# A change to a kernel

A Trainium2 kernel in raw Bass. Each change is traced through the code before it is run; then its result is given, and at the end why.

## The inputs

The reference program's inputs, by name, type and shape:

~~~text
L0_attn_a_hidden_states: float32 [2, 1024, 128]
L0_attn_a_norm_w: float32 [128]
L0_attn_a_W_in: float32 [128, 512]
L0_attn_a_conv_w: float32 [256, 1, 4]
L0_attn_a_W_x: float32 [256, 96]
L0_attn_a_W_dt: float32 [64, 256]
L0_attn_a_b_dt: float32 [256]
L0_attn_a_A_log: float32 [256, 16]
L0_attn_a_D_param: float32 [256]
L0_attn_a_W_out: float32 [256, 128]
L0_attn_b_W_query: float32 [128, 128]
L0_attn_b_W_key: float32 [128, 128]
L0_attn_b_W_value: float32 [128, 128]
L0_ffn_W1: float32 [128, 512]
L0_ffn_b1: float32 [512]
L0_ffn_quantum_phases: float32 [512]
L0_ffn_quantum_weights_real: float32 [512]
L0_ffn_quantum_weights_imag: float32 [512]
L0_ffn_W2: float32 [512, 128]
L0_ffn_b2: float32 [128]
~~~

## The kernel

This version passes the check below. Parts that the changes do not touch are left out, as marked.

~~~python
from contextlib import ExitStack
import numpy as np
import concourse.bass as bass
from concourse import mybir
ALU = mybir.AluOpType
ACT = mybir.ActivationFunctionType
AX_X = mybir.AxisListType.X
F32 = mybir.dt.float32
BF16 = mybir.dt.bfloat16
P = 128
BATCH, SEQ, D = 2, 1024, 128
TILES = SEQ // P
E, NST, RANK, KCONV = 256, 16, 64, 4
EH = E // P
F = 512
FC = F // P
CH = 512
NCH = SEQ // CH
TPC = CH // P
B_ROWS, C_ROWS, LOW_ROWS = (0, 64, 96), 32, 96
SLOTS = 4
STEPS = NST * EH
NPT = 4
# ... lines 24 to 41 left out
ALONE = (
    [("x_in", 0)] + convolved(0, 0) + [("taps", 0), ("x_out", 0, 1), ("x_out", 0, 0), ("softplus_tables", 0)]
    + [("norm_rest", 0), ("xdb", 0), ("xdb_out", 0), ("dt", 0, 0), ("dt", 0, 1), ("softplus", 0)]
    + [("b3_high", 0), ("b3_rest", 0), ("b3_mid", 0), ("b3_low", 0), ("du", 0)]
)
BESIDE = [
# ... lines 48 to 56 left out
    [("softplus", 1), ("norm", 1, 5), ("b3_rest", 1), ("turn", 3), ("x", 2, 0, 0)],
    [("du", 1), ("b3_mid", 1), ("turned", 3), ("x", 2, 0, 1)],
# ... lines 59 to 69 left out
    [("xdb_out", 3), ("b3_high", 2), ("dt", 2, 0), ("dt", 2, 1)],
    [("dt", 3, 0), ("b3_rest", 2)],
    [("softplus", 2), ("b3_mid", 2)],
    [("b3_low", 2)],
    [("z", 2, 0), ("z", 2, 1), ("b3_high", 3)],
    outs("z", 2) + [("z", 3, 0), ("du", 2)],
    [("z", 3, 1), ("half_turn", 0)],
    outs("z", 3) + [("half_turned", 0)],
    [],
    [],
]
HALVES = [("norm2", 0, 0), ("norm2", 0, 1), ("norm3", 0, 0), ("norm3", 0, 1), ("norm4", 0, 0), ("norm2", 1, 0),
          ("norm2", 1, 1), ("norm4", 0, 1), ("norm3", 1, 0), ("norm3", 1, 1), ("norm4", 1, 0), ("norm4", 1, 1)]
GROUPS = [h for h in HALVES if h[0] != "norm3"]
ROOTS_FIRST = 5
HT = TILES // 2
KEY = (4, 7, 10, 14, 17, 21, 24, 27)
PROJECT = 20
Y_OF_U = ((2, 3), (2, 3), (6, 9), (3, 7))
def key_tile_at(m, after):
    return KEY.index(m - after) if m - after in KEY else None
MIDWAY = {17: [("x", 3, 1, 1)], 24: [("dt", 3, 1)]}
NORM_PARTS = 3
for _p in range(NORM_PARTS):
    BESIDE[24].append(("half_norm", 0, _p))
def side_use(step):
    name, k = step[:2]
    if name == "half_turn":
        return [("half", k, 1)]
    if name in ("turn", "xdb"):
        return [(name, k, 1)]
    if name == "x_in":
        return [("x1", k, 1)]
    if name in ("z", "dt") or name == "x" and step[3] == 0:
        return [(f"{name}{step[2]}", k, 1)]
    return []
SIDE_USES = (
    sum((side_use(s) for s in TURN_FIRST + ALONE), [])
    + sum((side_use(s) for n in range(NST + 4) for s in MIDWAY.get(n, []) + BESIDE[n]), []) + [("out", 0, 1)]
    + sum((side_use(s) for n in range(NST + 4, 2 * NST) for s in MIDWAY.get(n, []) + BESIDE[n]), []) + [("out", 1, 1)]
    + [("half", 1, 1), ("half", 2, 1), ("qkv", (0, 0), 3), ("half", 3, 1), ("qkv", (0, 1), 3), ("out", 2, 1),
       ("half", 4, 1), ("half", 5, 1), ("out", 3, 1), ("half", 6, 1), ("half", 7, 1),
       ("half", 8, 1), ("qkv", (1, 0), 3), ("half", 9, 1), ("qkv", (1, 1), 3), ("half", 10, 1), ("half", 11, 1)]
# ... lines 113 to 118 stand in the diff
    for _i in range(_n):
        _bank = FIXED.get((_s, _b), SIDE + (BANK[-1] - SIDE + 1) % 3 if BANK else SIDE)
        BEFORE.append(len(BANK) - BANK[::-1].index(_bank) if _bank in BANK else 0)
        BANK.append(_bank)
    DONE[_s, _b] = len(BANK)
def build(nc, hidden, norm_w, w_in, conv_w, w_x, w_dt, b_dt, a_log, d_param, w_out,
          w_q, w_k, w_v, w1, b1, phases, q_real, q_imag, w2, b2, out):
    with ExitStack() as ctx:
        def sb(name, shape, dt=F32):
            return ctx.enter_context(nc.sbuf_tensor(name, shape, dt))
        def sem(name):
            return ctx.enter_context(nc.semaphore(name))
        x_tok = sb("x_tok", [P, BATCH * TILES, D])
# ... lines 132 to 138 stand in the diff
        w1_sb = sb("w1_sb", [P, F])
        w2_sb = sb("w2_sb", [P, FC, D])
        wq_sb = sb("wq_sb", [P, D])
        wk_sb = sb("wk_sb", [P, D])
        wv_sb = sb("wv_sb", [P, D])
        normw_sb = sb("normw_sb", [P, 1])
        wconv = sb("wconv", [P, KCONV, E])
        bdt_sb = sb("bdt_sb", [P, EH])
        dpar_sb = sb("dpar_sb", [P, EH])
        a_sb = sb("a_sb", [P, EH, NST])
        b1_sb = sb("b1_sb", [P, FC])
        theta = sb("theta", [P, FC])
        wr_sb = sb("wr_sb", [P, FC])
        wi_sb = sb("wi_sb", [P, FC])
        b2_sb = sb("b2_sb", [P, D])
        rho = sb("rho", [P, FC])
        rho_turns = sb("rho_turns", [P, FC])
        b1_turns = sb("b1_turns", [P, FC])
        to_whole = sb("to_whole", [P, 1])
        trig = sb("trig", [P, 8, FC])
# ... lines 159 to 169 stand in the diff
        var_ln = sb("var_ln", [P, TILES])
        minus_half = sb("minus_half", [P, TILES])
        minus_one = sb("minus_one", [P, TILES])
        shift = sb("shift", [P, TILES])
        rstd = sb("rstd", [P, TILES])
        rstd2 = sb("rstd2", [P, TILES])
        one_rstd = sb("one_rstd", [P, TILES])
        minus_mean_rstd = sb("minus_mean_rstd", [P, TILES])
        u = sb("u", [P, BATCH, EH, SEQ])
        zs = sb("zs", [P, BATCH, EH, SEQ])
        delta = sb("delta", [P, BATCH, EH, SEQ])
        du = sb("du", [P, BATCH, EH, SEQ])
        xdb = sb("xdb", [P, SEQ])
        ebuf = sb("ebuf", [P, SEQ])
        sbuf_ = sb("sbuf_", [P, EH, SEQ])
        s2buf = sb("s2buf", [P, EH, SEQ])
# ... lines 186 to 192 stand in the diff
        rsum = sb("rsum", [P, 2])
        mx = sb("mx", [P, 2])
# ... lines 195 to 200 stand in the diff
        part = whole
        jbuf, sn, act_sb = as_slots(zs[:, 0, :, :]), as_slots(delta[:, 0, :, :]), as_slots(u[:, 0, :, :])
        pm = jbuf[:, :, :].rearrange("p (a s) t -> p a (s t)", a=2)
        pT = sn[:, :, :].rearrange("p (a s) (i d) -> p a (s i) d", a=2, d=P)
        vt = ebuf[:, :].rearrange("p (i d) -> p i d", d=D)
        def qT(b):
            return du[:, b, 0, :]
        def kT(b):
            return du[:, b, 1, :]
        bc_dram = nc.dram_tensor("bc_scratch", [BATCH, 2 * NST, SEQ], F32, kind="Internal").ap()
        ps = ctx.enter_context(nc.psum_tensor("ps", [P, 8, CH], F32))
        x_loaded = [sem(f"x_loaded{b}") for b in range(BATCH)]
        mamba_w_loaded = sem("mamba_w_loaded")
        x_rest_loaded = sem("x_rest_loaded")
        win_loaded = sem("win_loaded")
        wx_loaded = sem("wx_loaded")
        conv_w_loaded = sem("conv_w_loaded")
        taps_loaded = sem("taps_loaded")
        theta_loaded = sem("theta_loaded")
        sel_made = sem("sel_made")
        convolved_alone = sem("convolved_alone")
        small_w_loaded = sem("small_w_loaded")
        late_w_loaded = sem("late_w_loaded")
        consts_made = sem("consts_made")
        wproj_ready = sem("wproj_ready")
        wdt_cleared = sem("wdt_cleared")
        pool_chain = sem("pool_chain")
        act_chain = sem("act_chain")
        dve_chain = sem("dve_chain")
        win_scaled = sem("win_scaled")
        diag_ready = sem("diag_ready")
        trig_args = sem("trig_args")
        trig_done = sem("trig_done")
        a_exp = sem("a_exp")
        a_ready = sem("a_ready")
        side_filled = sem("side_filled")
        side_copied = sem("side_copied")
        xn_ready = sem("xn_ready")
        x1_ready = sem("x1_ready")
        x1_scales = sem("x1_scales")
        mamba_added = sem("mamba_added")
        var_ready = sem("var_ready")
        root_ready = sem("root_ready")
        wconv_ready = sem("wconv_ready")
        u_ready = sem("u_ready")
        z_ready = sem("z_ready")
        b3_high = sem("b3_high")
        b3_rest_ready = sem("b3_rest_ready")
        b3_mid_ready = sem("b3_mid_ready")
        b3_ready = sem("b3_ready")
        du_ready = sem("du_ready")
        c_stored = sem("c_stored")
        c_loaded = sem("c_loaded")
        dA_ready = sem("dA_ready")
        B_ready = sem("B_ready")
        dbu_ready = sem("dbu_ready")
        b_loaded = sem("b_loaded")
        pool_dbu_ready = sem("pool_dbu_ready")
        h_ready = sem("h_ready")
        prod_ready = sem("prod_ready")
        y_added = sem("y_added")
        y2_ready = sem("y2_ready")
        hid_in_psum = sem("hid_in_psum")
        part_ready = sem("part_ready")
        turns_ready = sem("turns_ready")
        whole_ready = sem("whole_ready")
        sin_ready = sem("sin_ready")
        q_ready = sem("q_ready")
        act_ready = sem("act_ready")
        act_used = sem("act_used")
        out_read = sem("out_read")
        scores_ready = sem("scores_ready")
        mx_ready = sem("mx_ready")
        negm_ready = sem("negm_ready")
        probs_ready = sem("probs_ready")
        rinv_ready = sem("rinv_ready")
        pT_in_psum = sem("pT_in_psum")
        pT_low = sem("pT_low")
        pT_high = sem("pT_high")
        attn_out = sem("attn_out")
        attn_added = sem("attn_added")
        x_final = sem("x_final")
        stored = sem("stored")
        class Chain:
            def __init__(self, eng, s):
                self.eng, self.s, self.n = eng, s, 0
            def add(self, ins):
                ins.then_inc(self.s, 1)
                self.n += 1
            def wait(self):
                self.eng.wait_ge(self.s, self.n)
            def link(self, ins):
                self.add(ins)
                self.wait()
        def is0(v):
            return isinstance(v, int) and v == 0
        x_dram = hidden.rearrange("b (t p) d -> b p t d", p=P)
        out_dram = out.rearrange("b (t p) d -> b p t d", p=P)
        def x_of(b):
            return x_tok[:, b * TILES:(b + 1) * TILES, :]
        def half_of(b, h):
            return x_of(b)[:, h * HT:(h + 1) * HT, :]
        def flat(ap):
            return ap.rearrange("p a t -> p (a t)")
        def cols(k):
            return slice(k % NCH * CH, (k % NCH + 1) * CH)
        def b3_full(k):
            return xdb[:, cols(k)]
        def xT_of(b):
            return xnT[:, b, KCONV - 1:]
        def turned_out(i):
            last = max([-1] + [j for j in range(i) if HALVES[j][2] == HALVES[i][2]])
            return DONE["half", last] if last >= 0 else DONE["turn", NCH + HALVES[i][2]]
        win_v = win_sb[:, :].rearrange("k (s p c) -> k s c p", s=2, c=EH)
        wconv_v = wconv[:, :, :].rearrange("k j (p c) -> k j c p", c=EH)
        wdt_v = wdt_sb[:, :].rearrange("k (p c) -> k c p", c=EH)
        w1_v = w1_sb[:, :].rearrange("k (p c) -> k c p", c=FC)
        convw_v = convw_sb.rearrange("q (p c k) -> q k c p", c=EH, k=KCONV)
        N_WIN, N_SMALL, N_MAMBA, N_LATE = 2, 3, 1 + RANK // NST, 9
        block = ctx.enter_context(nc.Block())
        @block.sync
        def _(sp):
            sp.dma_start(half_of(0, 0), x_dram[0][:, 0:HT, :]).then_inc(x_loaded[0], 16)
            sp.dma_start(theta[:, :], phases.rearrange("(p c) -> p c", c=FC)).then_inc(theta_loaded, 16)
            sp.dma_start(normw_sb[:, :], norm_w.rearrange("(p o) -> p o", o=1)).then_inc(win_loaded, 16)
            sp.dma_start(win_sb[:, :], w_in).then_inc(win_loaded, 16)
            sp.dma_start(convw_sb, conv_w.rearrange("e o k -> (e o k)").partition_broadcast(P)).then_inc(conv_w_loaded, 16)
            sp.dma_start(wx_sb[:, :, :], w_x.rearrange("(p c) r -> p c r", c=EH)).then_inc(wx_loaded, 16)
            sp.dma_start(a_sb[:, :, :], a_log.rearrange("(p c) n -> p c n", c=EH)).then_inc(small_w_loaded, 16)
            sp.dma_start(bdt_sb[:, :], b_dt.rearrange("(p c) -> p c", c=EH)).then_inc(small_w_loaded, 16)
            sp.dma_start(dpar_sb[:, :], d_param.rearrange("(p c) -> p c", c=EH)).then_inc(small_w_loaded, 16)
            sp.dma_start(taps[:, :, :], conv_w.rearrange("(p c) o k -> p c (o k)", c=EH)).then_inc(taps_loaded, 16)
            sp.dma_start(half_of(0, 1), x_dram[0][:, HT:, :]).then_inc(x_rest_loaded, 16)
            sp.wait_ge(wdt_cleared, 1)
            for j in range(RANK // NST):
                sp.dma_start(wdt_sb[32 * j + NST:32 * (j + 1), :], w_dt[j * NST:(j + 1) * NST, :]).then_inc(mamba_w_loaded, 16)
            sp.dma_start(wout_sb[:, :, :], w_out.rearrange("(p c) d -> p c d", c=EH)).then_inc(mamba_w_loaded, 16)
            sp.dma_start(x_of(1), x_dram[1]).then_inc(x_loaded[1], 16)
            for dst, src in ((b1_sb, b1), (wr_sb, q_real), (wi_sb, q_imag)):
                sp.dma_start(dst[:, :], src.rearrange("(p c) -> p c", c=FC)).then_inc(late_w_loaded, 16)
            sp.dma_start(b2_sb[:, :], b2.partition_broadcast(P)).then_inc(late_w_loaded, 16)
            sp.dma_start(w1_sb[:, :], w1).then_inc(late_w_loaded, 16)
            sp.dma_start(w2_sb[:, :, :], w2.rearrange("(p c) d -> p c d", c=FC)).then_inc(late_w_loaded, 16)
            for dst, src in ((wq_sb, w_q), (wk_sb, w_k), (wv_sb, w_v)):
                sp.dma_start(dst[:, :], src).then_inc(late_w_loaded, 16)
            for q in range(BATCH * NCH):
                b, c = q // NCH, q % NCH
                sp.wait_ge(side_copied, DONE["xdb", q])
                sp.dma_start(bc_dram[b, NST:, c * CH:(c + 1) * CH], xdb[C_ROWS:C_ROWS + NST, cols(q)]).then_inc(c_stored, 16)
                sp.dma_start(bc_dram[b, 0:NST, c * CH:(c + 1) * CH], xdb[0:NST, cols(q)]).then_inc(c_stored, 16)
                sp.wait_ge(c_stored, 32 * (q + 1))
# ... lines 352 to 360 stand in the diff
                    sp.dma_start(c_all[:, 2 * g:2 * g + 2, :], src).then_inc(c_loaded, 16)
                    sp.wait_ge(c_loaded, 16 * (q * NST // 2 + g + 1))
            finals = [g for g in GROUPS if g[0] == "norm4"]
            for i, (_, b, h) in enumerate(finals):
                sp.wait_ge(x_final, i + 1)
                sp.dma_start(out_dram[b][:, h * HT:(h + 1) * HT, :], half_of(b, h)).then_inc(stored, 16)
            sp.wait_ge(stored, 16 * len(finals))
        @block.gpsimd
        def _(pool):
            chain = Chain(pool, pool_chain)
            g = nc.gpsimd
            g.memset(to_whole[:, :], ROUND).then_inc(pool_chain, 1)
            chain.n += 1
            chain.link(g.memset(ident[:, :], 0.0))
            g.affine_select(out=ident[:, :], in_=ident[:, :], compare_op=ALU.not_equal, fill=1.0, base=0,
                            pattern=[[-1, P]], channel_multiplier=1).then_inc(consts_made, 1)
            chain.link(g.memset(minus_half[:, :], -0.5))
            chain.link(g.memset(minus_one[:, :], -1.0))
            g.memset(wdt_sb[:, :], 0.0).then_inc(wdt_cleared, 1)
            def selected(row):
                return ident[:, row:row + NST]
            pool.wait_ge(consts_made, 1)
            g.tensor_tensor(sel[:, :], selected(B_ROWS[0]), selected(B_ROWS[1]), ALU.add).then_inc(sel_made, 1)
            pool.wait_ge(sel_made, 1)
            g.tensor_tensor(sel[:, :], sel[:, :], selected(B_ROWS[2]), ALU.add).then_inc(sel_made, 1)
            pool.wait_ge(sel_made, 2)
            g.tensor_copy(bsel[:, :, :], sel[:, :].unsqueeze(2).to_broadcast([P, NST, P])).then_inc(consts_made, 1)
            def root(n):
                if n < ROOTS_FIRST:
                    lo, hi = ((0, HT), (HT, TILES), (0, TILES), (0, TILES), (0, TILES))[n]
                    src, dst = (var_ln, rstd) if n in (2, 4) else (var_eps, rstd2)
                else:
                    h = HALVES[n - ROOTS_FIRST][2]
                    lo, hi, src, dst = h * HT, (h + 1) * HT, var_eps, rstd
                pool.wait_ge(var_ready, n + 1)
                g.tensor_tensor(dst[:, lo:hi], src[:, lo:hi], minus_half[:, lo:hi], ALU.pow).then_inc(root_ready, 1)
            def normalise(i):
                _, b, h = HALVES[i]
                lo, hi = h * HT, (h + 1) * HT
                root(ROOTS_FIRST + i)
                pool.wait_ge(root_ready, ROOTS_FIRST + i + 1)
                chain.link(g.tensor_tensor(shift[:, lo:hi], mv[:, lo:hi, 0], rstd[:, lo:hi], ALU.mult))
                chain.link(g.tensor_tensor(shift[:, lo:hi], shift[:, lo:hi], minus_one[:, lo:hi], ALU.mult))
                pool.wait_ge(side_filled, turned_out(i))
                for t in range(lo, hi):
                    ins = g.tensor_scalar(xn[:, t, :], x_of(b)[:, t, :], rstd[:, t:t + 1], shift[:, t:t + 1], ALU.mult, ALU.add)
                ins.then_inc(xn_ready, 1)
            root(0)
            pool.wait_ge(wx_loaded, 16)
            for row in B_ROWS:
                g.tensor_copy(wproj[:, :, row:row + NST], wx_sb[:, :, RANK:RANK + NST])
            g.tensor_copy(wproj[:, :, C_ROWS:C_ROWS + NST], wx_sb[:, :, RANK + NST:])
            for j in range(RANK // NST):
                ins = g.tensor_copy(wproj[:, :, 32 * j + NST:32 * (j + 1)], wx_sb[:, :, j * NST:(j + 1) * NST])
            ins.then_inc(wproj_ready, 1)
            root(1)
            root(2)
            def products(q, i, r):
                k = i * (2 * NPT) + (q * STEPS + 2 * r)
                c_row = flat(c_all[:, bass.ds(i * NPT + r, 1), :])
                for h in range(EH):
                    if h == 0 and r % 2 == 0:
                        pool.wait_ge(c_loaded, i * 32 + (16 * (q * NST // 2 + r // 2 + 1)))
                    pool.wait_ge(h_ready, k + (h + 1))
                    if not (q == 0 and is0(i) and r < 2):
                        pool.wait_ge(y_added, k + (h + 1 - SLOTS))
                    if not isinstance(i, int):
# ... lines 428 to 438 stand in the diff
                    root(k)
                elif name == "half_norm" and args[0] == NORM_PARTS - 1:
                    normalise(k)
                elif name == "du" and k >= NCH:
                    delta_u(k)
            def delta_u(k):
                b = k // NCH
                pool.wait_ge(side_copied, DONE["dt1", k])
                g.tensor_tensor(du[:, b, :, cols(k)], delta[:, b, :, cols(k)], u[:, b, :, cols(k)], ALU.mult).then_inc(du_ready, 1)
            def beside(n):
                for st in BESIDE[n]:
                    step(*st)
            for q in range(NCH):
                for n in range(NST):
                    products(q, n // NPT, n % NPT)
                    beside(NST * q + n)
            root(ROOTS_FIRST + 1)
            normalise(2)
            normalise(3)
            for m in range(2 * NST):
                products(NCH + m // NST, m % NST // NPT, m % NPT)
                if m == 5:
                    delta_u(NCH + 1)
                if m == 23:
                    normalise(4)
                elif m == 28:
                    normalise(5)
            root(ROOTS_FIRST + 6)
            normalise(7)
            root(ROOTS_FIRST + 8)
            root(ROOTS_FIRST + 9)
            normalise(10)
            root(ROOTS_FIRST + 11)
        @block.scalar
        def _(act):
            chain = Chain(act, act_chain)
            s = nc.scalar
            def exp_tables():
                s.preload_act_table_set("natural_log_exp_and_others")
            def softplus_tables():
                s.preload_act_table_set("softplus")
            def silu_sin_tables():
                s.preload_act_table_set("silu_and_others")
            def copy_out(use, dsts, bias=None, func=None, uses=1, first=0):
                for t, dst in enumerate(dsts):
                    w = FIRST[use] + first + t
                    act.wait_ge(side_filled, w + 1)
                    src = ps[:, BANK[w], :]
                    if func is not None and bias is None:
                        s.activation(dst, src, func).then_inc(side_copied, 1)
                    elif func is not None:
                        s.activation(dst, src, func, bias=bias).then_inc(side_copied, 1)
                    else:
                        s.copy(dst, src).then_inc(side_copied, uses)
            def halves(ap):
                return [ap[:, t * CH:(t + 1) * CH] for t in range(2)]
# ... lines 495 to 497 left out
            def step(name, k, *args):
# ... lines 499 to 503 left out
                elif name in ("x_out", "z_out"):
                    h = args[0]
                    if (name, k, h) == ("x_out", 0, 1):
                        act.wait_ge(convolved_alone, KCONV)
# ... lines 508 to 538 left out
                elif name == "b3_mid" and k:
                    act.wait_ge(b3_rest_ready, k + 1)
                    s.copy(b3[B_ROWS[1]:, b, cols(k)], b3_rest[B_ROWS[1]:, :]).then_inc(b3_mid_ready, 1)
# ... lines 542 to 553 left out
            def decays(q, i, r):
                b, c = q // NCH, q % NCH
                k = i * (2 * NPT) + (q * STEPS + 2 * r)
                for h in range(EH):
                    if not (q == 0 and is0(i) and r == 0):
                        act.wait_ge(h_ready, k + (h - 1))
                    s.activation(ps[:, DA + h, :], delta[:, b, h, c * CH:(c + 1) * CH], ACT.Exp,
                                 scale=a_sb[:, h, bass.ds(i * NPT + r, 1)]).then_inc(dA_ready, 1)
                    if c == 0 and not (is0(i) and r == 0):
                        sl = (2 * r + h - 2) % SLOTS
                        s.copy(state[:, bass.ds(i * (2 * NPT) + (2 * r + h - 2), 1)], hs[:, sl, CH - 1:CH])
            def last_states(q):
                for j in range(STEPS - 2, STEPS):
                    act.wait_ge(h_ready, q * STEPS + j + 1)
                    chain.add(s.copy(state[:, j:j + 1], hs[:, j % SLOTS, CH - 1:CH]))
            def mamba_out(q):
                copy_out(("out", q), [y2[:, 0, :]])
            def ffn(groups, aside):
                units = [FC * g_ + f for g_ in groups for f in range(FC)]
                late = {0: (1, 4), 2: (1,), 6: ()}[groups[0]]
                def turns(U):
                    act.wait_ge(hid_in_psum, U + 1)
                    s.activation(turn[:, U % SLOTS, :], ps[:, UP[(U - units[0]) % 3], :], ACT.Identity, bias=b1_turns[:, U % FC:U % FC + 1],
                                 scale=TENTH_TURN).then_inc(turns_ready, 1)
                def whole_turns(U):
                    act.wait_ge(turns_ready, U + 1)
                    s.activation(whole[:, U % SLOTS, :], turn[:, U % SLOTS, :], ACT.Identity, bias=to_whole[:, :]).then_inc(whole_ready, 1)
                def sine(U):
                    act.wait_ge(part_ready, U + 1)
                    s.activation(sn[:, U % SLOTS, :], part[:, U % SLOTS, :], ACT.Sin, scale=-2 * PI_LO).then_inc(sin_ready, 1)
# ... lines 584 to 627 left out
            for q in range(NCH):
                act.wait_ge(du_ready, q + 1)
                for n in range(NST):
                    decays(q, n // NPT, n % NPT)
# ... lines 632 to 645 left out
            act.wait_ge(q_ready, 2 * FC)
            for m in range(2 * NST):
# ... lines 648 to 650 left out
                decays(q, n // NPT, n % NPT)
# ... lines 652 to 711 left out
        def _(dve):
# ... lines 713 to 719 left out
            def twice_normed(lo, hi):
                chain.wait()
                v_.tensor_scalar(var_eps[:, lo:hi], mv[:, lo:hi, 1], 1.0 + RMS_EPS, RMS_EPS * LN_EPS, ALU.mult, ALU.add).then_inc(var_ready, 1)
# ... lines 723 to 739 left out
            def normalise(b, dst, scale, lo, hi, signal, every):
                for t in range(lo, hi):
                    ins = v_.tensor_scalar(dst[:, t, :], x_of(b)[:, t, :], mv[:, t, 0:1], scale[:, t:t + 1],
                                           ALU.subtract, ALU.mult)
# ... lines 744 to 753 left out
            def norm_step(b, p):
# ... lines 755 to 759 left out
                elif p == 5:
# ... lines 761 to 764 left out
                    v_.scalar_tensor_tensor(minus_mean_rstd[:, :], mv[:, :, 0], -1.0, rstd[:, :], ALU.mult, ALU.mult).then_inc(x1_scales, 1)
# ... lines 766 to 768 left out
            def step(name, k, *args):
# ... lines 770 to 772 left out
                elif name == "taps":
                    taps_alone()
                elif name == "norm_rest":
                    norm_rest()
                elif name == "coef":
                    coefficients()
                elif name == "half_norm":
                    half_norm(k, args)
                elif name == "x1" and k:
                    dve.wait_ge(x1_scales, k + 1)
                    for t in range(TILES):
                        ins = v_.tensor_scalar(x_of(k)[:, t, :], x_of(k)[:, t, :], one_rstd[:, t:t + 1], minus_mean_rstd[:, t:t + 1],
                                               ALU.mult, ALU.add)
                    ins.then_inc(x1_ready, 1)
                elif name == "b3_high" and k == 0:
                    dve.wait_ge(side_copied, DONE["xdb", k])
                    v_.tensor_copy(b3[:, b, cols(k)], b3_full(k)).then_inc(b3_high, 1)
                elif name == "b3_mid" and k == 0:
                    dve.wait_ge(b3_rest_ready, k + 1)
                    v_.tensor_copy(b3[B_ROWS[1]:, b, cols(k)], b3_rest[B_ROWS[1]:, :]).then_inc(b3_mid_ready, 1)
                elif name == "b3_rest":
                    dve.wait_ge(b3_high, k + 1)
                    if k:
                        dve.wait_ge(b3_ready, k)
                    low = slice(B_ROWS[1], P)
                    v_.tensor_tensor(b3_rest[low, :], b3_full(k)[low, :], b3[low, b, cols(k)], ALU.subtract).then_inc(b3_rest_ready, 1)
                elif name == "b3_low":
                    dve.wait_ge(b3_mid_ready, k + 1)
                    low = b3[LOW_ROWS:, b, cols(k)]
                    v_.tensor_tensor(low, b3_rest[LOW_ROWS:, :], low, ALU.subtract).then_inc(b3_ready, 1)
                elif name == "du" and k < NCH:
                    if k:
                        dve.wait_ge(side_copied, DONE["dt1", k])
                        v_.tensor_tensor(du[:, b, :, cols(k)], delta[:, b, :, cols(k)], u[:, b, :, cols(k)], ALU.mult).then_inc(du_ready, 1)
                        return
                    for h in range(EH):
                        dve.wait_ge(side_copied, DONE[f"dt{h}", k])
                        ins = v_.tensor_tensor(du[:, b, h, cols(k)], delta[:, b, h, cols(k)], u[:, b, h, cols(k)], ALU.mult)
                    ins.then_inc(du_ready, 1)
            def beside(n):
                for st in BESIDE[n]:
                    step(*st)
            def drive(q, i, r):
                b, c = q // NCH, q % NCH
                for h in range(EH):
                    if h == 0:
# ... lines 819 to 835 stand in the diff
                    if not (q == 0 and is0(i) and r < 2):
                        dve.wait_ge(prod_ready, k + (h + 1 - SLOTS))
                    initial = 0.0 if c == 0 else state[:, bass.ds(i * (2 * NPT) + (2 * r + h), 1)]
                    v_.tensor_tensor_scan(hs[:, sl, :], ps[:, DA + h, :], dbu[:, sl, :], initial, ALU.mult, ALU.add)\
                        .then_inc(h_ready, 1)
            def first_drive(q):
                dve.wait_ge(du_ready, q + 1)
                drive(q, 0, 0)
            def scan_state(q, i, r):
                first = (q, i, r) == (0, 0, 0)
                if first:
                    scan(q, i, r)
                if not (isinstance(i, int) and i * NPT + r == NST - 1):
                    drive(q, i + (r + 1) // NPT, (r + 1) % NPT)
                if q % NCH and i * NPT + r == 1:
                    gate(q - 1)
                if not first:
                    scan(q, i, r)
            def gate(q):
                b, c = q // NCH, q % NCH
                dve.wait_ge(y_added, STEPS * (q + 1))
                dve.wait_ge(z_ready, b + 1)
                for h in range(EH):
                    v_.tensor_tensor(y2[:, h, :], ps[:, YY + h, :], zs[:, b, h, c * CH:(c + 1) * CH], ALU.mult).then_inc(y2_ready, 1)
            def add_mamba(q):
                b, c = q // NCH, q % NCH
                dve.wait_ge(x1_ready, b + 1)
                xs = flat(x_of(b)[:, TPC * c:TPC * (c + 1), :])
                if q % NCH:
                    dve.wait_ge(side_filled, DONE["out", q])
                    src = ps[:, BANK[FIRST["out", q]], :]
                else:
                    dve.wait_ge(side_copied, DONE["out", q])
                    src = y2[:, 0, :]
                v_.tensor_tensor(xs, src, xs, ALU.add).then_inc(mamba_added, 1)
                dve.wait_ge(mamba_added, q + 1)
            def half_normalise(i):
                _, b, h = HALVES[i]
                root_known(ROOTS_FIRST + i)
                dve.wait_ge(xn_ready, 2 * BATCH + i)
                dve.wait_ge(side_filled, turned_out(i))
                normalise(b, xn, rstd, h * HT, (h + 1) * HT, xn_ready, HT)
            def ffn(groups, aside):
                units = [FC * g_ + f for g_ in groups for f in range(FC)]
                def minus_part(U):
                    sl = U % SLOTS
# ... lines 882 to 884 left out
                def quantum(U):
                    sl, f = U % SLOTS, U % FC
                    dve.wait_ge(sin_ready, U + 1)
                    if U >= SLOTS:
                        dve.wait_ge(act_used, U - SLOTS + 1)
                    v_.scalar_tensor_tensor(act_sb[:, sl, :], sn[:, sl, :], coef[:, f:f + 1], ps[:, UP[(U - units[0]) % 3], :], ALU.mult, ALU.add)\
                        .then_inc(q_ready, 1)
                def relu(U):
                    sl, f = U % SLOTS, U % FC
                    dve.wait_ge(q_ready, U + 1)
                    v_.tensor_scalar(act_sb[:, sl, :], act_sb[:, sl, :], b1_sb[:, f:f + 1], 0.0, ALU.add, ALU.max).then_inc(act_ready, 1)
                def add_out(g_):
                    norm, b, h = GROUPS[g_]
                    dve.wait_ge(act_used, FC * (g_ + 1))
# ... lines 899 to 906 left out
                for n in range(n_units + lag):
# ... lines 908 to 919 left out
                    if n >= lag and units[n - lag] % FC == FC - 1:
                        add_out(units[n - lag] // FC)
            def row_max(J, par, bank):
# ... lines 923 to 925 left out
                v_.tensor_scalar(negm[:, par:par + 1], mx[:, par:par + 1], -QK, None, ALU.mult).then_inc(negm_ready, 1)
# ... lines 927 to 931 left out
            def add_attention(J, par, bank):
# ... lines 933 to 935 left out
                v_.scalar_tensor_tensor(xs, ps[:, bank, 0:D], rinv[:, par:par + 1], xs, ALU.mult, ALU.add).then_inc(attn_added, 1)
            v_.memset(xnT[:, :, 0:KCONV - 1], 0.0)
# ... lines 938 to 942 left out
            chain.link(v_.tensor_scalar(kk, theta[:, :], INV_2PI, ROUND, ALU.mult, ALU.add))
            chain.link(v_.tensor_scalar(kk, kk, ROUND, None, ALU.subtract))
            chain.link(v_.scalar_tensor_tensor(r, kk, -C1, theta[:, :], ALU.mult, ALU.add))
            chain.link(v_.scalar_tensor_tensor(r, kk, -C2, r, ALU.mult, ALU.add))
            chain.link(v_.scalar_tensor_tensor(rho[:, :], kk, -C3, r, ALU.mult, ALU.add))
# ... lines 948 to 950 left out
            v_.tensor_scalar(win_sb[:, :], win_sb[:, :], normw_sb[:, :], None, ALU.mult).then_inc(win_scaled, 1)
            dve.wait_ge(conv_w_loaded, 16)
            dve.wait_ge(win_scaled, 1)
            def scaled_taps(h):
                for tap in range(KCONV):
                    v_.tensor_tensor(wconv_v[:, tap, h, :], win_v[:, 0, h, :], convw_v[:, tap, h, :], ALU.mult).then_inc(wconv_ready, 1)
            scaled_taps(0)
            chain.link(v_.tensor_scalar(kk, rho[:, :], np.pi / 2, None, ALU.add))
            chain.link(v_.tensor_scalar(r, kk, np.pi, -TWO_PI, ALU.is_gt, ALU.mult))
            chain.link(v_.tensor_tensor(kk, kk, r, ALU.add))
            chain.add(v_.tensor_scalar(rho_turns[:, :], rho[:, :], INV_2PI, None, ALU.mult))
            chain.add(v_.tensor_scalar(trig[:, 0, :], rho[:, :], PI_LO, -PI_LO, ALU.min, ALU.max))
            v_.tensor_scalar(trig[:, 1, :], kk, PI_LO, -PI_LO, ALU.min, ALU.max).then_inc(trig_args, 1)
            dve.wait_ge(a_exp, 1)
            v_.tensor_scalar(a_sb[:, :, :], a_sb[:, :, :], -1.0, None, ALU.mult).then_inc(a_ready, 1)
            def taps_alone():
                dve.wait_ge(taps_loaded, 16)
                dve.wait_ge(side_filled, DONE["x1", 0])
                src, dst = ps[:, BANK[FIRST["x1", 0]], :], u[:, 0, 1, 0:CH]
                v_.tensor_scalar(dst, src, taps[:, 1, KCONV - 1:KCONV], None, ALU.mult).then_inc(convolved_alone, 1)
                for d in range(1, KCONV):
                    dve.wait_ge(convolved_alone, d)
                    v_.scalar_tensor_tensor(dst[:, d:], src[:, :CH - d], taps[:, 1, KCONV - 1 - d:KCONV - d], dst[:, d:],
                                            ALU.mult, ALU.add).then_inc(convolved_alone, 1)
            def norm_rest():
# ... lines 976 to 985 left out
                for h in range(EH):
                    v_.tensor_scalar(diag_d[:, h, :], ident[:, :], dpar_sb[:, h:h + 1], None, ALU.mult).then_inc(diag_ready, 1)
            def coefficients():
                dve.wait_ge(late_w_loaded, 16 * N_LATE)
                dve.wait_ge(trig_done, 1)
                chain.link(v_.tensor_tensor(trig[:, 6, :], trig[:, 5, :], wr_sb[:, :], ALU.mult))
                chain.link(v_.tensor_tensor(trig[:, 7, :], trig[:, 4, :], wi_sb[:, :], ALU.mult))
                chain.link(v_.tensor_tensor(trig[:, 6, :], trig[:, 6, :], trig[:, 7, :], ALU.add))
                chain.link(v_.tensor_tensor(trig[:, 6, :], trig[:, 6, :], wi_sb[:, :], ALU.mult))
                chain.link(v_.tensor_scalar(coef[:, :], trig[:, 6, :], 0.1, None, ALU.mult))
                chain.link(v_.scalar_tensor_tensor(b1_turns[:, :], b1_sb[:, :], TENTH_TURN, rho_turns[:, :], ALU.mult, ALU.add))
# ... lines 997 to 999 left out
            for q in range(NCH):
                for n in range(NST):
                    scan_state(q, n // NPT, n % NPT)
# ... lines 1003 to 1007 left out
            def aside(n, j):
                if (n, j) == (4, 1):
                    step("b3_rest", 2 * NCH - 1)
# ... lines 1011 to 1024 left out
            for m in range(2 * NST):
                q, n = NCH + m // NST, m % NST
                scan_state(q, n // NPT, n % NPT)
# ... lines 1028 to 1098 left out
        def _(pe):
# ... lines 1100 to 1112 left out
            def step(name, k, *args):
# ... lines 1114 to 1126 left out
                elif name == "x":
                    h, part = args
                    use = (f"x{h}", k)
                    if (k, h, part) == (1, 1, 0):
                        pe.wait_ge(wconv_ready, EH * KCONV)
# ... lines 1132 to 1134 left out
                    for tap in (2 * part, 2 * part + 1):
                        if k == 0 and h == 0:
                            pe.wait_ge(wconv_ready, tap + 1)
                        ins = mm(ps[:, bank, :], wconv_v[:, tap, h, :], xnT[:, b, tap + c * CH:tap + (c + 1) * CH],
                                 start=(tap == 0), stop=(tap == KCONV - 1))
# ... lines 1140 to 1167 left out
            def b_row(q, i, r):
                b, c = q // NCH, q % NCH
                if not (q == 0 and is0(i) and r == 0):
                    pe.wait_ge(dbu_ready, i * (2 * NPT) + (q * STEPS + 2 * r))
                mm(ps[:, BB, :], flat(bsel[:, bass.ds(i * NPT + r, 1), :]), b3[:, b, c * CH:(c + 1) * CH],
                   start=True, stop=True).then_inc(B_ready, 1)
            def y_sum(q, i, r):
                for h in range(EH):
                    pe.wait_ge(prod_ready, i * (2 * NPT) + (q * STEPS + 2 * r + h + 1))
                    mm(ps[:, YY + h, :], ident[:, :], prod[:, (2 * r + h) % SLOTS, :], start=is0(i) and r == 0, stop=True,
                       skip_group_check=True).then_inc(y_added, 1)
            def y_of_u(q, h):
                b, c = q // NCH, q % NCH
                mm(ps[:, YY + h, :], diag_d[:, h, :], u[:, b, h, c * CH:(c + 1) * CH], start=False, stop=True, skip_group_check=True)
            def scan_state(q, i, r):
                state_n = i * NPT + r if isinstance(i, int) else None
# ... lines 1184 to 1190 left out
                if state_n != NST - 2 and state_n != NST - 1:
                    b_row(q, i + (r + 2) // NPT, (r + 2) % NPT)
# ... lines 1193 to 1200 left out
                if state_n in Y_OF_U[q]:
                    y_of_u(q, Y_OF_U[q].index(state_n))
                if state_n != 0:
                    y_sum(q, i - (1 if r == 0 else 0), (r - 1) % NPT)
                elif q % NCH:
                    y_sum(q - 1, NST // NPT - 1, NPT - 1)
            def project_y(q):
                pe.wait_ge(y2_ready, EH * (q + 1))
                if q >= NCH:
                    pe.wait_ge(attn_added, (q - NCH + 1) * NPT)
                bank = side_bank(("out", q), 0)
                for i in range(TPC):
                    for h in range(EH):
                        ins = mm(ps[:, bank, i * D:(i + 1) * D], y2[:, h, i * P:(i + 1) * P], wout_sb[:, h, :],
                                 start=(h == 0), stop=(h == EH - 1), skip_group_check=True)
                ins.then_inc(side_filled, 1)
            def up(U, first):
                _, b, h = GROUPS[U // FC]
                if U >= 3:
                    pe.wait_ge(q_ready, U - 2)
                if U % FC == 0:
                    pe.wait_ge(side_copied, DONE["half", HALVES.index(GROUPS[U // FC])])
                mm(ps[:, UP[(U - first) % 3], :], w1_v[:, U % FC, :], xT_of(b)[:, cols(h)], start=True, stop=True).then_inc(hid_in_psum, 1)
            def ffn(groups, aside, gated=0, split=()):
                units = [FC * g_ + f for g_ in groups for f in range(FC)]
                def down(U):
                    g_, f = U // FC, U % FC
# ... lines 1228 to 1235 left out
                    for i in range(TPC):
                        ins = mm(ps[:, SUM[g_ % 2], i * D:(i + 1) * D], act_sb[:, U % SLOTS, i * P:(i + 1) * P], w2_sb[:, f, :],
                                 start=False, stop=(f == FC - 1), skip_group_check=True)
# ... lines 1239 to 1249 left out
            def qkv(b, h, q=True, k=True, v=True):
                pe.wait_ge(side_copied, DONE["half", HALVES.index(("norm3", b, h))])
# ... lines 1252 to 1262 left out
            def scores(kt, b, bank, halves=(0, 1)):
                for t in halves:
                    ins = mm(ps[:, bank + t, :], kt, qT(b)[:, t * CH:(t + 1) * CH], start=True, stop=True)
# ... lines 1266 to 1289 left out
            for q in range(NCH):
                for n in range(NST):
                    if q and n == NST - 1:
                        pe.wait_ge(late_w_loaded, 16 * N_LATE)
                        pe.wait_ge(dbu_ready, STEPS * NCH)
                        up(0, 0)
                    scan_state(q, n // NPT, n % NPT)
# ... lines 1297 to 1300 left out
            def aside(n, j):
                if (n, j) == (0, 0):
                    y_sum(NCH - 1, NST // NPT - 1, NPT - 1)
# ... lines 1304 to 1309 left out
                elif (n, j) == (8, 0):
                    pe.wait_ge(q_ready, 2 * FC - 1)
# ... lines 1312 to 1315 left out
            for m in range(2 * NST):
                q, n = NCH + m // NST, m % NST
                if m == 2 * NST - 1:
                    pe.wait_ge(dbu_ready, STEPS * NCH * BATCH)
                    up(2 * FC, 2 * FC)
# ... lines 1321 to 1324 left out
                scan_state(q, n // NPT, n % NPT)
# ... lines 1326 to 1353 left out
            def aside(n, j):
                if (n, j) == (0, 0):
                    y_sum(2 * NCH - 1, NST // NPT - 1, NPT - 1)
# ... lines 1357 to 1377 left out
            pe.wait_ge(q_ready, 6 * FC)
# ... lines 1379 to 1388 left out
            for j in range(TILES):
# ... lines 1390 to 1396 left out
                else:
                    up(6 * FC, 6 * FC)
# ... lines 1399 to 1408 left out
def kernel(**inputs):
# ... lines 1410 to 1421 left out
    return tuple(r.results[0][f"out_{i}_dram"] for i in range(len(_OUTS)))[0]
~~~

## The check

Each version is built for the chip and then run in the instruction-level simulator with its race detector on. The run must end, and the outputs must be finite and agree with the reference within bounds. A version can fail by a data race, a semaphore race, a deadlock, NaN or inf, wrong values, a read of memory that it has not written, or a refusal by the build. The simulator fills memory that was never written with NaN and refuses most reads of bytes that still belong to an earlier tile.

## Change 1, to the kernel above

~~~diff
--- before.py
+++ after.py
@@ -113,6 +113,8 @@
 )
 FIRST, DONE = {}, {}
 FIXED = {("out", 2): SIDE + 2, ("half", 4): SIDE + 2, ("half", 10): DA}
+POOL_STATES = tuple(range(NPT - 1, NST, 2))
+B_FIRST = 2
 BANK, BEFORE = [], []
 for _s, _b, _n in SIDE_USES:
     FIRST[_s, _b] = len(BANK)
@@ -132,7 +134,6 @@
         xn = sb("xn", [P, TILES, D])
         xnT = sb("xnT", [P, BATCH, KCONV - 1 + SEQ])
         win_sb = sb("win_sb", [P, 2 * E])
-        wx_sb = sb("wx_sb", [P, EH, RANK + 2 * NST])
         wproj = sb("wproj", [P, EH, P])
         wdt_sb = sb("wdt_sb", [P, E])
         wout_sb = sb("wout_sb", [P, EH, D])
@@ -159,11 +160,8 @@
         coef = sb("coef", [P, FC])
         ident = sb("ident", [P, P])
         diag_d = sb("diag_d", [P, EH, P])
-        sel = sb("sel", [P, NST])
         bsel = sb("bsel", [P, NST, P], BF16)
         b3 = sb("b3", [P, BATCH, SEQ], BF16)
-        b3_rest = sb("b3_rest", [P, CH])
-        taps = sb("taps", [P, EH, KCONV])
         stats = sb("stats", [P, TILES, 6])
         mv = sb("mv", [P, TILES, 2])
         var_eps = sb("var_eps", [P, TILES])
@@ -186,7 +184,7 @@
         c_all = sb("c_all", [P, NST, CH])
         dbu = sb("dbu", [P, SLOTS, CH])
         hs = sb("hs", [P, SLOTS, CH])
-        b_rows = sb("b_rows", [P, NST // NPT, CH])
+        b_rows = sb("b_rows", [P, len(POOL_STATES), CH])
         prod = sb("prod", [P, SLOTS, CH])
         state = sb("state", [P, STEPS])
         y2 = sb("y2", [P, EH, CH])
@@ -195,6 +193,10 @@
         negm = sb("negm", [P, 2])
         rinv = sb("rinv", [P, 2])
         convw_sb = hs[:, 0:E * KCONV // CH, :].rearrange("p s t -> p (s t)")
+        b3_rest = y2[:, EH - 1, :]
+        wx_sb = c_all[:, NST - 1, 0:EH * (RANK + 2 * NST)].rearrange("p (c r) -> p c r", c=EH)
+        taps = c_all[:, NST - 2, 0:EH * KCONV].rearrange("p (c k) -> p c k", c=EH)
+        sel = c_all[:, NST - 3, 0:NST]
         def as_slots(t):
             return t.rearrange("p h (s t) -> p (h s) t", t=CH)
         turn, whole = as_slots(sbuf_[:, :, :]), as_slots(s2buf[:, :, :])
@@ -352,9 +354,12 @@
                 for g in range(NST // 2):
                     if g == (NST // 2 - 1 if q else 1):
                         if q:
-                            sp.wait_ge(pool_dbu_ready, NST // NPT * q)
-                        src = bc_dram[b, NPT - 1:NST:NPT, c * CH:(c + 1) * CH].partition_broadcast(P)
-                        sp.dma_start(b_rows[:, :, :], src).then_inc(b_loaded, 16)
+                            sp.wait_ge(pool_dbu_ready, len(POOL_STATES) * q)
+                        src = bc_dram[b, NPT - 1:NPT + 2 * B_FIRST - 2:2, c * CH:(c + 1) * CH].partition_broadcast(P)
+                        sp.dma_start(b_rows[:, 0:B_FIRST, :], src).then_inc(b_loaded, 16)
+                    if g == (NST // 2 - 1 if q else 2):
+                        src = bc_dram[b, NPT - 1 + 2 * B_FIRST:NST:2, c * CH:(c + 1) * CH].partition_broadcast(P)
+                        sp.dma_start(b_rows[:, B_FIRST:, :], src).then_inc(b_loaded, 16)
                     if q:
                         sp.wait_ge(prod_ready, STEPS * (q - 1) + 4 * (g + 1))
                     src = bc_dram[b, NST + 2 * g:NST + 2 * g + 2, c * CH:(c + 1) * CH].partition_broadcast(P)
@@ -428,11 +433,12 @@
                         pool.nop(nofuse=True)
                     sl = (2 * r + h) % SLOTS
                     g.tensor_tensor(prod[:, sl, :], hs[:, sl, :], c_row, ALU.mult).then_inc(prod_ready, 1)
-                if r == 1:
+                if i * NPT + r + 2 in POOL_STATES:
                     b, c = q // NCH, q % NCH
-                    pool.wait_ge(b_loaded, 16 * (q + 1))
+                    row = POOL_STATES.index(i * NPT + r + 2)
+                    pool.wait_ge(b_loaded, 16 * (2 * q + (1 if row < B_FIRST else 2)))
                     pool.wait_ge(du_ready, q + 1)
-                    g.tensor_tensor(dbu[:, SLOTS - 1, :], b_rows[:, i, :], du[:, b, 1, c * CH:(c + 1) * CH], ALU.mult)\
+                    g.tensor_tensor(dbu[:, SLOTS - 1, :], b_rows[:, row, :], du[:, b, 1, c * CH:(c + 1) * CH], ALU.mult)\
                         .then_inc(pool_dbu_ready, 1)
             def step(name, k, *args):
                 if name == "root":
@@ -819,17 +825,17 @@
                         dve.wait_ge(B_ready, i * NPT + (q * NST + r + 1))
                     if not (q == 0 and is0(i) and r < 2):
                         dve.wait_ge(h_ready, i * (2 * NPT) + (q * STEPS + 2 * r + h + 1 - SLOTS))
-                    if (r, h) == (NPT - 1, 1):
+                    if i * NPT + r in POOL_STATES and h == 1:
                         continue
                     v_.tensor_tensor(dbu[:, (2 * r + h) % SLOTS, :], ps[:, BB, :], du[:, b, h, c * CH:(c + 1) * CH], ALU.mult)\
-                        .then_inc(dbu_ready, EH if r == NPT - 1 else 1)
+                        .then_inc(dbu_ready, EH if i * NPT + r in POOL_STATES else 1)
             def scan(q, i, r):
                 c = q % NCH
                 k = i * (2 * NPT) + (q * STEPS + 2 * r)
                 for h in range(EH):
                     sl = (2 * r + h) % SLOTS
-                    if (r, h) == (NPT - 1, 1):
-                        dve.wait_ge(pool_dbu_ready, NST // NPT * q + i + 1)
+                    if i * NPT + r in POOL_STATES and h == 1:
+                        dve.wait_ge(pool_dbu_ready, len(POOL_STATES) * q + POOL_STATES.index(i * NPT + r) + 1)
                     else:
                         dve.wait_ge(dbu_ready, k + (h + 1))
                     dve.wait_ge(dA_ready, k + (h + 1))
~~~

### Trace

1. The diff in order.
- Constants: `POOL_STATES = range(3, 16, 2)` and `B_FIRST = 2`.
- Separate tensors `wx_sb`, `sel`, `b3_rest`, `taps` go. They become views: `wx_sb` in `c_all` row 15, `taps` in row 14, `sel` in row 13, `b3_rest` in `y2[:, 1, :]`.
- `b_rows` grows from 4 rows to 7.
- SP: two loads of `b_rows` per chunk, both on `b_loaded`, and the reuse wait becomes 7·q.
- Pool: `products` makes `dbu` slot 3 for state n+2 and waits `b_loaded` at 16·(2q+1) or 16·(2q+2).
- DVE: `drive` and `scan` skip or wait by `POOL_STATES` membership.

2. Space. `b_rows` gains 3·2048 = 6144 bytes; the removed tensors free 768 + 64 + 2048 + 32 = 2912, so the net is +3232.
- `x_tok` 8192, `xn` 4096, `xnT` 8216, `win_sb` 2048, `wproj`/`wdt_sb`/`wout_sb` 3072: 25624.
- `w1_sb`, `w2_sb`, q/k/v weights 5632, `normw_sb` 4, `wconv` 4096: 35356.
- `bdt_sb` to `trig` 900, then `coef` 16, `ident` 512, `diag_d` 1024, `bsel` 4096, `b3` 4096: 46000.
- `stats`, `mv` and the nine small statistics tensors 544: 46544.
- Four tensors of 16384: 112080. `xdb`, `ebuf`, `sbuf_`, `s2buf` 24576: 136656.
- `c_all` 32768, `dbu` 8192, `hs` 8192, `b_rows` 14336, `prod` 8192, `state` 128, `y2` 4096: 212560. The last four small ones add 32: 212592.
The Trainium skill's SBUF page gives about 208 KiB usable, 212992 bytes. If small tensors are rounded to 32 bytes, about 336 more gives 212928, still inside.

3. Are the row slices right? The first is `NPT - 1:NPT + 2 * B_FIRST - 2:2` = 3:6:2, rows 3 and 5, into `b_rows[:, 0:2]`. The second is 7:16:2, rows 7, 9, 11, 13, 15, into `b_rows[:, 2:]`, five rows. Both shapes match, and `POOL_STATES.index` gives state 3 row 0, state 5 row 1, state 15 row 6.

4. `c_all` views. `wx_sb` takes 2·96 = 192 of 512 columns, `taps` 8, `sel` 16. The overwriters are the C loads: g=6 writes rows 12 and 13, g=7 rows 14 and 15. For q=0 they follow `sp.wait_ge(side_copied, DONE["xdb", 0])`. Can `wx_sb` still be read then? Its only printed readers are the Pool copies ending in `wproj_ready`, and the xdb product needs `wproj`. `sel` is last read by the `bsel` copy, earlier on Pool than those copies; each Q7 core finishes its share in order. `taps` is last read by the convolution whose fourth increment the ACT step `("x_out", 0, 1)` awaits with `act.wait_ge(convolved_alone, KCONV)`, before `("xdb_out", 0)` in ALONE. All three die before the C loads. The PE lines between are left out, but these data dependencies carry the order.

5. `b3_rest` in `y2[:, 1, :]`. Chunk 0 and chunk 1 use it before `gate(0)` at step 17: if each omitted BESIDE line is one entry, `("b3_rest", 1)` is entry 9. `b3_rest(2)` at entry 23 overwrites the half that `project_y(0)` reads on PE. Is that read over? DVE waits `b3_high` 3, and ACT reaches `("b3_high", 2)` after `("xdb_out", 3)` of entry 22; the `out` 0 use stands in SIDE_USES ahead of entries from 20 on, and `side_copied` counts in that order. That orders it if `("xdb", 3)` sits at entry 20 or later, which is left out. `b3_rest(3)` at `aside(4, 1)` against `project_y(1)` depends on lines left out too (1011 to 1024). No fault is shown by printed lines.

6. `dbu` slot 3. Odd states have h=1 in slot (2r+1)%4 = 3. At n=1 the Pool has waited `h_ready` for state 1, h=1, so its scan has read slot 3 before the write for state 3. At n=3 it has waited for state 3, and at n=13 for state 13, then writes state 15. The next chunk's state 1 is written by DVE after `h_ready` shows state 15's scan. State n+1 is even and uses slots 0 and 1. No overlap arises.

7. Counts. Pool increments seven times per chunk (n = 1, 3, ..., 13); `scan` waits 7q+1 through 7q+7. `dbu_ready` rises by 2 at h=0 of a pool state, so state 5 leaves it at 12 and state 6, h=0 waits 13. `b_row` waits 2s, met after the one read of BB by DVE in a pool state. Totals of 32 per chunk stay.

8. Deadlock? For q=0 the first B load precedes C load g=1 and the second precedes g=2. Products n=1 needs the first, n=5 the second. For q=1, SP at g=7 waits `pool_dbu_ready` 7, given after products(0, 13); the following wait on `prod_ready` 32 does not hold the B loads. Products(1, 1) then has both. No cycle. The 7q wait also covers reuse of all seven rows.

9. Does `b_loaded` ≥ 16·(2q+1) identify the first load? For q=1, SP issues `sp.dma_start(b_rows[:, 0:B_FIRST, :], src).then_inc(b_loaded, 16)` and directly after it `sp.dma_start(b_rows[:, B_FIRST:, :], src).then_inc(b_loaded, 16)`, since both conditions are g == 7. Nothing waits on `b_loaded` between. The count starts at 32; Pool at n=1 waits 48 and reads row 0. Both loads raise the same count, so 48 can be reached by increments from the second load while the first has not landed. The Trainium skill's DMA page warns of this: two DMAs in flight sharing one semaphore, and completion that is not FIFO per issuing engine.

10. For q=0 the loads are apart: after the first comes the C load g=1 and `sp.wait_ge(c_loaded, ...)` for it. That waits for another DMA. Formerly one load per chunk was issued, the next only after `pool_dbu_ready` showed the prior count consumed, so the wait was exact. The C loads are each awaited before the next, and `c_stored` is awaited only at the total of both. From chunk 1 on, the new intermediate wait has no such guard.

11. Weighing. Space is tight but fits; the slots, row indices and counts of the Pool handoff agree. The `y2` alias carries some risk in omitted lines. The fault on printed lines is the intermediate `b_loaded` wait with two unordered loads outstanding, present from chunk 1 on. Simulated timing may still deliver the right data, so the likely first report is a semaphore race. What could spare it is a detector that treats loads on one SP queue as completing in order.

Verdict before the run: it fails with a semaphore race (chance of passing: 24 in 100).

### Result

The version was refused by the build.

~~~text
AssertionError: ran out of SBUF while allocating tensor mx (dt.float32[128, 2]); need 8B, have 24B (base=229320, top=229344)
  line 1426, in kernel: build(nc, *args)
  line 192, in build: mx = sb("mx", [P, 2])
  line 130, in sb: return ctx.enter_context(nc.sbuf_tensor(name, shape, dt))
~~~

## Trying a fix

The build stops at `mx`: it asks for 8 bytes, while base 229320 and top 229344 leave 24, less than one 32-byte step. Step 2 reached 212928 against 212992 and called that a fit. `mx`, `negm` and `rinv` are each still to be placed; at 32 bytes a step they reach 229416 or more, at least 72 bytes past top. The growth of `b_rows` to `len(POOL_STATES)` rows, 6144 bytes against 2912 freed, set this off. A repair has to free three steps, 96 bytes, and keep the seven rows. `rsum`, `mx`, `negm` and `rinv` hold 32 bytes together but take four steps; as slices of one tensor they take one, and no lifetimes change. Step 9's fault on `b_loaded` stands behind this one and is mended too: each of the two loads gets its own semaphore.

~~~diff
--- before.py
+++ after.py
@@ -189,8 +189,6 @@
         state = sb("state", [P, STEPS])
         y2 = sb("y2", [P, EH, CH])
-        rsum = sb("rsum", [P, 2])
-        mx = sb("mx", [P, 2])
-        negm = sb("negm", [P, 2])
-        rinv = sb("rinv", [P, 2])
+        row_stats = sb("row_stats", [P, 4, 2])
+        rsum, mx, negm, rinv = [row_stats[:, j, :] for j in range(4)]
         convw_sb = hs[:, 0:E * KCONV // CH, :].rearrange("p s t -> p (s t)")
         b3_rest = y2[:, EH - 1, :]
@@ -258,4 +256,5 @@
         dbu_ready = sem("dbu_ready")
         b_loaded = sem("b_loaded")
+        b_rest_loaded = sem("b_rest_loaded")
         pool_dbu_ready = sem("pool_dbu_ready")
         h_ready = sem("h_ready")
@@ -360,5 +359,5 @@
                     if g == (NST // 2 - 1 if q else 2):
                         src = bc_dram[b, NPT - 1 + 2 * B_FIRST:NST:2, c * CH:(c + 1) * CH].partition_broadcast(P)
-                        sp.dma_start(b_rows[:, B_FIRST:, :], src).then_inc(b_loaded, 16)
+                        sp.dma_start(b_rows[:, B_FIRST:, :], src).then_inc(b_rest_loaded, 16)
                     if q:
                         sp.wait_ge(prod_ready, STEPS * (q - 1) + 4 * (g + 1))
@@ -437,5 +436,5 @@
                     b, c = q // NCH, q % NCH
                     row = POOL_STATES.index(i * NPT + r + 2)
-                    pool.wait_ge(b_loaded, 16 * (2 * q + (1 if row < B_FIRST else 2)))
+                    pool.wait_ge(b_loaded if row < B_FIRST else b_rest_loaded, 16 * (q + 1))
                     pool.wait_ge(du_ready, q + 1)
                     g.tensor_tensor(dbu[:, SLOTS - 1, :], b_rows[:, row, :], du[:, b, 1, c * CH:(c + 1) * CH], ALU.mult)\
~~~

One 32-byte tensor in place of four steps frees 96 bytes and ends at or below top 229344; if starts are aligned to 32, the fit is exact. With one load per chunk on each of `b_loaded` and `b_rest_loaded`, the wait for 7q products orders every next load after the Pool's waits. The slices stay disjoint. What remains is the aliasing of `b3_rest` with `y2`, and of `wx_sb`, `taps` and `sel` with `c_all`, partly in left-out lines. Chance of passing: 77 in 100.

The patched version passed the check.

The run confirms that the space and the two semaphores together pass; the patched version was not run on a chip. The patch cures the shortage and keeps all seven rows of `b_rows` and both loads, giving up no overlap. The split of `b_loaded` was never run alone, so the race of step 9 stays a reading of the code. Small tensors such as `normw_sb` and `to_whole` still take 32 bytes each and could be packed too.

## Why change 1 failed

What decides is padded space under the allocator's own limit. The tensors through `rsum` come to 212568 bytes raw, or 212808 with each earlier one padded to 32. The refusal of 8 bytes with 24 left fits starts on 32-byte multiples, which is inferred from the message.

Counting back from the base leaves 16512 bytes below the tensors: 16 KiB plus 128. The top lies 32 below 224 KiB, so 212832 bytes are available. All tensors padded need 212928, which is 96 too many. Before the change they needed 3232 fewer raw bytes, and that spare room protected the small tensors at the end.

On a chip. The build refuses this version, so no program exists and nothing reaches a chip.

The trace in hindsight. Step 2 went wrong, and step 11 repeated it as "tight but fits". Its sums were right: a recount confirms 212592 bytes raw and 212928 padded. The error was the limit: "about 208 KiB usable" on the Trainium skill's SBUF page was treated as exactly 212992, leaving a supposed 64 bytes. A margin of 64 bytes against a figure marked "about" could not close the question. It should have been the leading risk, since the build comes before any simulated race.

The fault named in steps 9 and 10 was never reached in a run. On the code, from chunk 1 on, an increment of the second load is ordered neither after the Pool's wait nor after the increments of the first load that the wait counts. Whether the detector would have reported it is not shown. The patched version does not have it: the second load increments `b_rest_loaded`, and each semaphore is awaited at `16 * (q + 1)`.

To carry over. When a change grows an SBUF tensor in a nearly full raw Bass kernel, pad every tensor to 32 bytes and treat the skill's "about 208 KiB" as an upper estimate: a margin of tens of bytes is a likely refusal, ranked ahead of any run-time fault.
